# A change to a kernel

A Trainium2 kernel in Tile for eight cores. Each change is traced through the code before it is run; then its result is given, and at the end why.

## The inputs

From the reference program:

~~~python
kernel_name = 'mk_seq_preln_d1_jaxref_r4_321969'
~~~

The reference program's inputs, by name, type and shape, before any split over the cores:

~~~text
L0_attn_x: bfloat16 [1, 2048, 512]
L0_attn_Wq: bfloat16 [2048, 512]
L0_attn_Wk: bfloat16 [512, 512]
L0_attn_Wv: bfloat16 [512, 512]
L0_attn_Wo: bfloat16 [512, 2048]
L0_ffn_w_cls: bfloat16 [64, 512]
L0_ffn_bias: bfloat16 [64]
L0_ffn_w_gate_up: bfloat16 [32, 512, 512]
L0_ffn_w_down: bfloat16 [32, 256, 512]
~~~

## The kernel

This version passes the check below. Lines that stand in the diff are not repeated here, as marked.

~~~python
import numpy as np
import ml_dtypes
import concourse.bass as bass
from concourse import mybir
from concourse.kernels.custom_comms.mesh import (
    tile_mesh_allgather_device,
    tile_mesh_alltoall_device,
)
BF = mybir.dt.bfloat16
F32 = mybir.dt.float32
I32 = mybir.dt.int32
U32 = mybir.dt.uint32
AF = mybir.ActivationFunctionType
OP = mybir.AluOpType
AX = mybir.AxisListType
G8 = [list(range(8))]
KV = ("core_a", "core_b")
ALL = ("core_a", "core_b", "hbm")
S, D, HD = 2048, 512, 128
# ... lines 20 to 25 stand in the diff
        "L0_attn_Wk": (KV, None),
        "L0_attn_Wv": (KV, None),
        "L0_attn_Wo": (None, KV),
        "L0_ffn_w_gate_up": (ALL, None, None),
        "L0_ffn_w_down": (ALL, None, None),
    }
def bc(ap, axis, n):
    shape = list(ap.shape)
    shape[axis] = n
    return ap.broadcast_to(shape)
def _tables():
    inv = 1.0 / 10000.0 ** (np.arange(0, HD, 2, dtype=np.float32) / HD)
    t = np.arange(S, dtype=np.float32)
    fr = np.outer(t, inv).astype(np.float32)
    emb = np.concatenate([fr, fr], -1)
    cs = np.stack([np.cos(emb).T, np.sin(emb).T], 1)
    cs = cs.reshape(HD, 2, 2, HALF).transpose(2, 0, 1, 3)
    return np.ascontiguousarray(cs).astype(ml_dtypes.bfloat16)
def _consts():
    k = np.arange(128)
    ident = np.eye(128)
    rot = np.zeros((128, 128))
    for m in range(64):
        rot[m + 64, m] = -1.0
        rot[m, m + 64] = 1.0
# ... lines 51 to 74 stand in the diff
    hm_d = nc.inline_tensor(hm, name="half_tab")
    pid_s = SY.partition_id()
    pid_v = V.partition_id()
    with tc.tile_pool(name="sb", bufs=1) as sb, \
# ... lines 79 to 95 stand in the diff
        A.dma_start(out=wn[:, 2:6, :], in_=ins["L0_attn_Wq"][:, :].rearrange("(n p) d -> p n d", p=128))
        cs = sb.tile([128, 2, HALF], BF, name="cs")
        SY.dma_start(out=cs[:], in_=cs_d[bass.ds(pid_s % 2, 1)].rearrange("o d c t -> (o d) c t"))
        hm_t = sb.tile([128, 1], F32, name="hm_t")
        SY.dma_start(out=hm_t[:], in_=hm_d[bass.ds(pid_s, 1)].rearrange("o p f -> (o p) f"))
        won = sb.tile([128, 4, D], BF, name="won")
# ... lines 102 to 112 stand in the diff
        P.memset(zero[:], 0.0)
        acc = dr.tile([3072, D], BF, name="acc")
        accv = acc[:].rearrange("(n p) d -> p n d", p=128)
        for e in range(4):
            SY.dma_start(out=wgu[:, e], in_=ins["L0_ffn_w_gate_up"][e].rearrange("(k p) f -> p k f", p=128))
            SY.dma_start(out=wdn[:, e], in_=ins["L0_ffn_w_down"][e].rearrange("(k p) f -> p k f", p=128))
        for j in range(4):
            SY.dma_start(out=accv[:, j * 4:j * 4 + 4, :], in_=zero[:])
        ident = cst[:, 0:128]
        rot = cst[:, 128:256]
# ... lines 123 to 387 stand in the diff
                for f in range(2):
                    for k in range(4):
# ... lines 390 to 419 stand in the diff
~~~

## The check

Each version is built for the chip and then run in the instruction-level simulator with its race detector on. The run must end, and the outputs must be finite and agree with the reference within bounds. A version can fail by a data race, a semaphore race, a deadlock, NaN or inf, wrong values, a read of memory that it has not written, or a refusal by the build. The simulator fills memory that was never written with NaN and refuses most reads of bytes that still belong to an earlier tile. Tile gives a tile its slot at its first write; tiles of one tag take their slots in the order in which the code first writes them, while other ready work may be reordered; a deadlock over slots is found when the kernel is built.

## Change 1, to the kernel above

~~~diff
--- before.py
+++ after.py
@@ -20,6 +20,8 @@
 HALF = 1024
 NT = 8
 VE = 132
+XE = 544
+PE_ = 640
 def input_shard_spec():
     return {
         "L0_attn_Wq": (KV, None),
@@ -51,24 +53,27 @@
     caus = (k[None, :] >= k[:, None]).astype(np.float64)
     strict = (k[:, None] < k[None, :]).astype(np.float64)
     ones = np.ones((128, 128))
-    i32 = np.tile(np.arange(32)[None], (128, 1))
+    i32 = np.tile(np.repeat(np.arange(32), 4)[None], (128, 1))
     i8 = np.tile(np.arange(8)[None], (128, 1))
-    jj = np.tile(np.arange(16)[None], (128, 1))
-    c = np.concatenate([ident, rot, caus, strict, ones, i32, i8, jj], 1)
+    jj = np.tile(np.arange(16)[None] + 1, (128, 1))
+    pick = (k[:, None] // 4 == np.arange(32)[None]).astype(np.float64)
+    diag = np.tile((k[:, None] % 4 == np.arange(4)[None]).astype(np.float64), (1, 16))
+    c = np.concatenate([ident, rot, caus, strict, ones, i32, i8, jj, pick, diag], 1)
     return c.astype(ml_dtypes.bfloat16)
 def kernel(tc, ins, outs):
     nc = tc.nc
     V, A, P, T, SY = nc.vector, nc.scalar, nc.gpsimd, nc.tensor, nc.sync
     x = ins["L0_attn_x"][0]
     out = outs[0][0]
-    cst_d = nc.inline_tensor(_consts(), name="cst_tab")
+    cst_np = _consts()
+    cst_d = nc.inline_tensor(cst_np, name="cst_tab")
     cs_d = nc.inline_tensor(_tables(), name="rope_tab")
     f32c = np.zeros((128, 16), np.float32)
     f32c[:, 0] = np.arange(128)
     f32c[:, 1] = 1e-5
-    f32c[:, 2] = -0.5
+    f32c[:, 2] = 1e-6
     for c in range(8):
-        f32c[:, 8 + c] = 2048 + c * 128 + np.arange(128)
+        f32c[:, 8 + c] = 2048 + c * 128 + np.arange(128) + 128
     fc_d = nc.inline_tensor(f32c, name="f32_tab")
     hm = np.zeros((8, 128, 1), np.float32)
     hm[1::2] = 1.0
@@ -79,17 +84,21 @@
             tc.tile_pool(name="wk", bufs=2) as wk, \
             tc.tile_pool(name="dr", bufs=1, space=bass.MemoryType.DRAM) as dr, \
             tc.tile_pool(name="ps", bufs=1, space=bass.MemoryType.PSUM) as ps:
-        def bank(dtype=F32, tag="mm", bufs=3, shape=None):
-            n = 512 if dtype == F32 else 1024
-            return ps.tile(shape or [128, n], dtype, tag=tag, bufs=bufs, name=tag)
+        def bank(dtype=F32, shape=None):
+            if dtype == F32:
+                return ps.tile(shape or [128, 512], dtype, tag="mm", bufs=6, name="mm")
+            return ps.tile(shape or [128, 1024], dtype, tag="tr", bufs=2, name="tr")
+        def work(shape, dtype, name, bufs=3):
+            return wk.tile(shape, dtype, name=name, bufs=bufs)
+        A.preload_act_table_set("natural_log_exp_and_others")
         xt = sb.tile([128, NT, D], BF, name="xt")
         xh = x[bass.ds((pid_s % 2) * HALF, HALF), :].rearrange("(n p) d -> p n d", p=128)
-        cst = sb.tile([128, 5 * 128 + 56], BF, name="cst")
-        SY.dma_start(out=xt[:, 0:2, :], in_=xh[:, 0:2, :])
-        A.dma_start(out=cst[:], in_=cst_d[:, :])
-        SY.dma_start(out=xt[:, 2:8, :], in_=xh[:, 2:8, :])
+        cst = sb.tile([128, cst_np.shape[1]], BF, name="cst")
         fc = sb.tile([128, 16], F32, name="fc")
         A.dma_start(out=fc[:], in_=fc_d[:, :])
+        A.dma_start(out=cst[:], in_=cst_d[:, :])
+        for b in range(4):
+            SY.dma_start(out=xt[:, 2 * b:2 * b + 2, :], in_=xh[:, 2 * b:2 * b + 2, :])
         wn = sb.tile([128, 6, D], BF, name="wn")
         A.dma_start(out=wn[:, 0, :], in_=ins["L0_attn_Wk"][:, :])
         A.dma_start(out=wn[:, 1, :], in_=ins["L0_attn_Wv"][:, :])
@@ -102,11 +111,11 @@
         SY.dma_start(out=won[:], in_=ins["L0_attn_Wo"][:, :].rearrange("(n p) d -> p n d", p=128))
         wcn = sb.tile([64, D], BF, name="wcn")
         SY.dma_start(out=wcn[:], in_=ins["L0_ffn_w_cls"][:, :])
+        xo = sb.tile([128, 2, D], BF, name="xo")
+        for hh in range(2):
+            SY.dma_start(out=xo[:, hh, :], in_=x[bass.ds(pid_s * 128 + hh * HALF, 128), :])
         biasb = sb.tile([128, 64], BF, name="biasb")
         SY.dma_start(out=biasb[:], in_=bc(ins["L0_ffn_bias"][:].unsqueeze(0), 0, 128))
-        xo = sb.tile([128, 2, D], BF, name="xo")
-        for hh in range(2):
-            SY.dma_start(out=xo[:, hh, :], in_=x[bass.ds(pid_s * 128 + hh * HALF, 128), :])
         wgu = sb.tile([128, 4, 4, D], BF, name="wgu")
         wdn = sb.tile([128, 4, 2, D], BF, name="wdn")
         zero = sb.tile([128, 4, D], BF, name="zero")
@@ -123,265 +132,322 @@
         caus = cst[:, 256:384]
         strict = cst[:, 384:512]
         ones = cst[:, 512:640]
-        io32 = cst[:, 640:672]
-        io8 = cst[:, 672:680]
-        io16 = cst[:, 680:696]
-        identf = sb.tile([128, 128], F32, name="identf")
-        V.tensor_copy(identf[:], ident)
+        io32 = cst[:, 640:768]
+        io8 = cst[:, 768:776]
+        io16 = cst[:, 776:792]
+        pick = cst[:, 792:824]
+        diag = cst[:, 824:888].rearrange("p (c e) -> p c e", e=4)
         wT = sb.tile([128, 6, 4, 128], BF, name="wT")
-        for r in range(6):
-            pt = bank(BF, "tr", 2, [128, 4, 128])
+        def wtrans(r):
+            pt = bank(BF, [128, 4, 128])
             for k in range(4):
                 T.transpose(pt[:, k, :], wn[:, r, k * 128:(k + 1) * 128], ident)
             A.copy(wT[:, r], pt[:])
-        xnT = sb.tile([128, 4, HALF], BF, name="xnT")
-        def rstd_of(mv, n, tag):
-            ve = wk.tile([128, n], F32, name="ve" + tag)
-            rs = wk.tile([128, n], F32, name="rs" + tag)
-            P.tensor_scalar(ve[:], mv[:, :, 1], 1e-5, None, op0=OP.add)
-            P.tensor_tensor(rs[:], ve[:], bc(fc[:, 2:3], 1, n), op=OP.pow)
-            return rs
-        for b in range(4):
-            st = wk.tile([128, 2, 6], F32, name="st")
-            mv = wk.tile([128, 2, 2], F32, name="mv")
+        arena = sb.tile([128, 9, HALF], BF, name="arena")
+        xnT = arena[:, 0:4, :]
+        def ln1(b):
+            st = work([128, 2, 6], F32, "st", 2)
+            mv = work([128, 2, 2], F32, "mv", 2)
             for i in range(2):
                 V.bn_stats(st[:, i, :], xt[:, 2 * b + i, :])
                 V.bn_aggr(mv[:, i, :], st[:, i, :])
-            rs = rstd_of(mv, 2, "1")
+            rs = work([128, 2], F32, "rs", 2)
+            lv = work([128, 2], F32, "lv", 2)
+            A.activation(lv[:], mv[:, :, 1], AF.Ln, bias=fc[:, 1:2])
+            A.activation(rs[:], lv[:], AF.Exp, scale=-0.5)
             for i in range(2):
                 t = 2 * b + i
-                xn = wk.tile([128, D], BF, name="xn")
+                xn = work([128, D], BF, "xn")
                 V.tensor_scalar(xn[:], xt[:, t, :], mv[:, i, 0:1], rs[:, i:i + 1], op0=OP.subtract, op1=OP.mult)
-                pt = bank(BF, "tr", 2, [128, 4, 128])
+                pt = bank(BF, [128, 4, 128])
                 for k in range(4):
                     T.transpose(pt[:, k, :], xn[:, k * 128:(k + 1) * 128], ident)
-                (V.tensor_copy if t % 2 == 0 else A.copy)(xnT[:, :, t * 128:(t + 1) * 128], pt[:])
-        fT = sb.tile([128, 5, HALF], BF, name="fT")
+                A.copy(xnT[:, :, t * 128:(t + 1) * 128], pt[:])
+        fT = arena[:, 4:9, :]
         def proj(row, slot, hf):
             pq = bank()
             tok = slice(hf * 512, hf * 512 + 512)
             for k in range(4):
                 T.matmul(pq[:], lhsT=wT[:, row, k, :], rhs=xnT[:, k, tok], start=k == 0, stop=k == 3)
-            qb = wk.tile([128, 512], BF, name="qb")
+            qb = work([128, 512], BF, "qb")
             A.copy(qb[:], pq[:])
-            qc = wk.tile([128, 512], BF, name="qc")
-            qs = wk.tile([128, 512], BF, name="qs")
+            qc = work([128, 512], BF, "qc")
+            qs = work([128, 512], BF, "qs")
             V.tensor_tensor(qc[:], qb[:], cs[:, 0, tok], op=OP.mult)
             P.tensor_tensor(qs[:], qb[:], cs[:, 1, tok], op=OP.mult)
             pr = bank()
             T.matmul(pr[:], lhsT=ident, rhs=qc[:], start=True, stop=False)
             T.matmul(pr[:], lhsT=rot, rhs=qs[:], start=False, stop=True)
-            r = wk.tile([128, 512], BF, name="rr")
+            r = work([128, 512], BF, "rr")
             A.activation(r[:], pr[:], AF.Relu, scale=-1.0)
-            e = wk.tile([128, 512], BF, name="ee")
+            e = work([128, 512], BF, "ee")
             A.activation(e[:], r[:], AF.Exp, scale=-1.0)
             V.scalar_tensor_tensor(fT[:, slot, tok], pr[:], 1.0, e[:], op0=OP.add, op1=OP.max)
-        for hf in range(2):
-            proj(0, 0, hf)
         ve = sb.tile([128, NT, VE], BF, name="vext")
-        V.memset(ve[:, :, 128:VE], 1.0)
+        P.memset(ve[:, :, 128:VE], 1.0)
         kf = sb.tile([128, NT, 128], BF, name="kf")
-        for b in range(2):
+        pre = sb.tile([128, NT + 1, VE], F32, name="pre")
+        P.memset(pre[:, 0, :], 0.0)
+        def vproj(b):
             pv = bank(shape=[128, 4, 128])
             for i in range(4):
                 t = 4 * b + i
                 for k in range(4):
                     T.matmul(pv[:, i, :], lhsT=xnT[:, k, t * 128:(t + 1) * 128], rhs=wT[:, 1, k, :], start=k == 0, stop=k == 3)
             A.copy(ve[:, 4 * b:4 * b + 4, 0:128], pv[:])
-            pt = bank(BF, "tr", 2, [128, 4, 128])
+        def kstate(b):
+            pt = bank(BF, [128, 4, 128])
             for i in range(4):
                 t = 4 * b + i
                 T.transpose(pt[:, i, :], fT[:, 0, t * 128:(t + 1) * 128], ident)
             V.tensor_copy(kf[:, 4 * b:4 * b + 4, :], pt[:])
-        pre = sb.tile([128, NT + 1, VE], F32, name="pre")
-        V.memset(pre[:, 0, :], 0.0)
-        for c0 in range(0, NT, 3):
-            dl = bank(shape=[128, 3, VE])
-            for t in range(c0, min(c0 + 3, NT)):
-                T.matmul(dl[:, t - c0, :], lhsT=kf[:, t, :], rhs=ve[:, t, :], start=True, stop=True)
-                V.tensor_tensor(pre[:, t + 1, :], dl[:, t - c0, :], pre[:, t, :], op=OP.add)
+            for c0 in range(4 * b, 4 * b + 4, 2):
+                dl = bank(shape=[128, 2, VE])
+                for t in range(c0, c0 + 2):
+                    T.matmul(dl[:, t - c0, :], lhsT=kf[:, t, :], rhs=ve[:, t, :], start=True, stop=True)
+                for t in range(c0, c0 + 2):
+                    V.tensor_tensor(pre[:, t + 1, :], dl[:, t - c0, :], pre[:, t, :], op=OP.add)
+        wtrans(0)
+        ln1(0)
+        ln1(1)
+        wtrans(1)
+        proj(0, 0, 0)
+        ln1(2)
+        ln1(3)
+        vproj(0)
+        proj(0, 0, 1)
+        kstate(0)
+        vproj(1)
+        wtrans(2)
+        kstate(1)
         st_mine = sb.tile([128, VE], BF, name="st_mine")
         V.tensor_copy(st_mine[:], pre[:, NT, :])
         st_all = sb.tile([128, 8, VE], BF, name="st_all")
         tile_mesh_allgather_device(tc, st_all[:], st_mine[:], "R P F -> S P R F", replica_groups=G8)
         for h in range(4):
-            for hf in range(2):
-                proj(2 + h, 1 + h, hf)
+            if h:
+                wtrans(2 + h)
+            proj(2 + h, 1 + h, 0)
         woT = sb.tile([128, 4, D], BF, name="woT")
         for h in range(4):
-            pt = bank(BF, "tr", 2, [128, 4, 128])
+            pt = bank(BF, [128, 4, 128])
             for o in range(4):
                 T.transpose(pt[:, o, :], won[:, o, h * 128:(h + 1) * 128], ident)
             A.copy(woT[:, h, :].rearrange("p (o c) -> p o c", o=4), pt[:])
-        wcT = sb.tile([128, 4, 64], F32, name="wcT")
-        pt = bank(BF, "tr", 2, [128, 4, 64])
+        wcT = sb.tile([128, 4, 64], BF, name="wcT")
+        pt = bank(BF, [128, 4, 64])
         for k in range(4):
             T.transpose(pt[:, k, :], wcn[:, k * 128:(k + 1) * 128], ident[0:64, 0:64])
-        A.copy(wcT[:], pt[:])
+        V.tensor_copy(wcT[:], pt[:])
+        wwc = sb.tile([128, 4, 64], BF, name="wwc")
+        pw = bank(shape=[128, 5, 64])
+        for h in range(4):
+            for o in range(4):
+                T.matmul(pw[:, h, :], lhsT=won[:, o, h * 128:(h + 1) * 128], rhs=wcT[:, o, :], start=o == 0, stop=o == 3)
+        for k in range(4):
+            T.matmul(pw[:, 4, :], lhsT=ones, rhs=wcT[:, k, :], start=k == 0, stop=k == 3)
+        V.tensor_copy(wwc[:], pw[:, 0:4, :])
+        rwc = sb.tile([128, 64], F32, name="rwc")
+        V.tensor_copy(rwc[:], pw[:, 4, :])
         sinit = sb.tile([128, VE], BF, name="sinit")
         sview = st_all[:].rearrange("p (g h) f -> p g h f", h=2)
         V.tensor_scalar(sinit[:], sview[:, bass.ds(pid_v // 2, 1), 0, :].rearrange("p o f -> p (o f)"), hm_t[:], None, op0=OP.mult)
         scb = sb.tile([128, NT, VE], BF, name="scb")
-        V.tensor_tensor(scb[:], pre[:, 0:NT, :], bc(sinit[:].unsqueeze(1), 1, NT), op=OP.add)
-        part = sb.tile([128, NT, D], BF, name="part")
-        for c in range(NT):
+        for c in range(0, NT, 2):
+            V.tensor_tensor(scb[:, c:c + 2, :], pre[:, c:c + 2, :], bc(sinit[:].unsqueeze(1), 1, 2), op=OP.add)
+        part = sb.tile([128, NT, PE_], BF, name="part")
+        pms, ots = {}, {}
+        def score(c):
             tok = slice(c * 128, (c + 1) * 128)
-            sc = scb[:, c, :]
             pscore = bank(shape=[128, 4, 128])
             T.matmul(pscore[:], lhsT=fT[:, 0, tok], rhs=fT[:, 1:5, tok], start=True, stop=True)
-            pm = wk.tile([128, 4, 128], BF, name="pm")
-            V.tensor_tensor(pm[:], pscore[:], bc(caus.unsqueeze(1), 1, 4), op=OP.mult)
-            num = ps.tile([128, 4, 256], F32, tag="num", bufs=1, name="num")
+            pms[c] = work([128, 4, 128], BF, "pm")
+            V.tensor_tensor(pms[c][:], pscore[:], bc(caus.unsqueeze(1), 1, 4), op=OP.mult)
+        def attend(c):
+            tok = slice(c * 128, (c + 1) * 128)
+            den = bank(shape=[128, 4, 128])
+            num = bank(shape=[128, 4, 128])
+            T.matmul(den[:], lhsT=bc(scb[:, c, 128:129], 1, 128), rhs=fT[:, 1:5, tok], start=True, stop=False)
+            T.matmul(den[:], lhsT=ones, rhs=pms[c][:], start=False, stop=True)
+            T.matmul(num[:], lhsT=scb[:, c, 0:128], rhs=fT[:, 1:5, tok], start=True, stop=False)
+            T.matmul(num[:], lhsT=ve[:, c, 0:128], rhs=pms[c][:], start=False, stop=True)
+            lnd = work([128, 4, 128], F32, "lnd")
+            A.activation(lnd[:], den[:], AF.Ln, bias=fc[:, 2:3])
+            rec = work([128, 4, 128], F32, "rec")
+            A.activation(rec[:], lnd[:], AF.Exp, scale=-1.0)
+            ots[c] = work([128, 4, 128], BF, "oT")
+            V.tensor_tensor(ots[c][:], num[:], rec[:], op=OP.mult)
+        def outproj(c):
+            po = bank()
+            pl = ps.tile([128, 64], F32, tag="tr", bufs=2, name="pl")
             for h in range(4):
-                T.matmul(num[:, h, 0:129], lhsT=fT[:, 1 + h, tok], rhs=sc[:, 0:129], start=True, stop=False)
-                T.matmul(num[:, h, 0:129], lhsT=pm[:, h, :], rhs=ve[:, c, 0:129], start=False, stop=True)
-            den = wk.tile([128, 4], F32, name="den")
-            V.tensor_scalar(den[:], num[:, :, 128], 1e-6, None, op0=OP.add)
-            rec = wk.tile([128, 4], F32, name="rec")
-            V.reciprocal(rec[:], den[:])
-            ob = wk.tile([128, 4, 128], BF, name="ob")
-            V.tensor_tensor(ob[:], num[:, :, 0:128], bc(rec[:].unsqueeze(2), 2, 128), op=OP.mult)
-            pt = bank(BF, "tr", 2, [128, 4, 128])
-            for h in range(4):
-                T.transpose(pt[:, h, :], ob[:, h, :], ident)
-            oT = wk.tile([128, 4, 128], BF, name="oT")
-            A.copy(oT[:], pt[:])
-            po = bank()
-            for h in range(4):
-                T.matmul(po[:], lhsT=oT[:, h, :], rhs=woT[:, h, :], start=h == 0, stop=h == 3)
-            (V.tensor_copy if c % 2 == 0 else A.copy)(part[:, c, :], po[:])
-        got = sb.tile([128, 8, D], BF, name="got")
+                T.matmul(po[:], lhsT=ots[c][:, h, :], rhs=woT[:, h, :], start=h == 0, stop=h == 3)
+                T.matmul(pl[:], lhsT=ots[c][:, h, :], rhs=wwc[:, h, :], start=h == 0, stop=h == 3)
+            A.copy(part[:, c, 0:512], po[:])
+            V.tensor_copy(part[:, c, 512:640].bitcast(F32), pl[:])
+        score(0)
+        for c in range(NT):
+            if c < 4:
+                proj(2 + c, 1 + c, 1)
+            if c + 1 < NT:
+                score(c + 1)
+            attend(c)
+            if c:
+                outproj(c - 1)
+            if c == 5:
+                xoT = sb.tile([128, 2, 4, 128], BF, name="xoT")
+                px_ = bank(shape=[128, 2, 64])
+                for hh in range(2):
+                    pt = bank(BF, [128, 4, 128])
+                    for k in range(4):
+                        T.transpose(pt[:, k, :], xo[:, hh, k * 128:(k + 1) * 128], ident)
+                    A.copy(xoT[:, hh], pt[:])
+                    for k in range(4):
+                        T.matmul(px_[:, hh, :], lhsT=xoT[:, hh, k, :], rhs=wcT[:, k, :], start=k == 0, stop=k == 3)
+                xlog = sb.tile([128, 2, 64], F32, name="xlog")
+                V.tensor_copy(xlog[:], px_[:])
+        outproj(NT - 1)
+        it8 = sb.tile([128, 8, 64], BF, name="it8")
+        P.tensor_copy(it8[:], bc(io8.unsqueeze(2), 2, 64))
+        hit = sb.tile([128, 8, 16, 4], BF, name="hit")
+        for e in range(4):
+            P.tensor_copy(hit[:, :, :, e], bc(io16.unsqueeze(1), 1, 8))
+        got = sb.tile([128, 8, PE_], BF, name="got")
         tile_mesh_alltoall_device(tc, got[:], part[:], replica_groups=G8)
         gv = got[:].rearrange("p (g h) f -> p g h f", h=2)
+        lraw = sb.tile([128, 2, 64], F32, name="lraw")
+        lsum = sb.tile([128, 2, 64], F32, name="lsum")
+        V.tensor_reduce(lsum[:], gv[:, :, :, 512:640].bitcast(F32).rearrange("p g h e -> p h e g"), axis=AX.X, op=OP.add)
+        V.tensor_tensor(lraw[:], lsum[:], xlog[:], op=OP.add)
         x1 = sb.tile([128, 2, D], F32, name="x1")
-        xn2 = sb.tile([128, 2, D], BF, name="xn2")
-        st = wk.tile([128, 2, 6], F32, name="st")
-        mv = wk.tile([128, 2, 2], F32, name="mv")
+        st = wk.tile([128, 2, 6], F32, name="st2")
+        mv = wk.tile([128, 2, 2], F32, name="mv2")
+        rs = wk.tile([128, 2], F32, name="rs2")
+        nmr = wk.tile([128, 2], F32, name="nmr")
+        lc = sb.tile([128, 2, 64], F32, name="lc")
         for hh in range(2):
             px = bank()
             T.matmul(px[:], lhsT=ident, rhs=xo[:, hh, :], start=True, stop=False)
             for g in range(4):
-                T.matmul(px[:], lhsT=ident, rhs=gv[:, g, hh, :], start=False, stop=g == 3)
+                T.matmul(px[:], lhsT=ident, rhs=gv[:, g, hh, 0:512], start=False, stop=g == 3)
             V.bn_stats(st[:, hh, :], px[:])
             A.copy(x1[:, hh, :], px[:])
             V.bn_aggr(mv[:, hh, :], st[:, hh, :])
-        rs = rstd_of(mv, 2, "2")
-        xn2f = sb.tile([128, 2, D], F32, name="xn2f")
-        xn2T = sb.tile([128, 2, 4, 128], F32, name="xn2T")
-        plog = bank(shape=[128, 2, 64])
-        for hh in range(2):
-            V.tensor_scalar(xn2f[:, hh, :], x1[:, hh, :], mv[:, hh, 0:1], rs[:, hh:hh + 1], op0=OP.subtract, op1=OP.mult)
-            P.tensor_copy(xn2[:, hh, :], xn2f[:, hh, :])
-            pt = bank(shape=[128, 4, 128])
-            for k in range(4):
-                T.transpose(pt[:, k, :], xn2f[:, hh, k * 128:(k + 1) * 128], identf[:])
-            (V.tensor_copy if hh == 0 else A.copy)(xn2T[:, hh], pt[:])
-            for k in range(4):
-                T.matmul(plog[:, hh, :], lhsT=xn2T[:, hh, k, :], rhs=wcT[:, k, :], start=k == 0, stop=k == 3)
+            nm = wk.tile([128, 1], F32, name="nm")
+            V.tensor_scalar(nm[:], mv[:, hh, 0:1], -1.0, None, op0=OP.mult)
+            V.scalar_tensor_tensor(lc[:, hh, :], rwc[:], nm[:], lraw[:, hh, :], op0=OP.mult, op1=OP.add)
+        lnv = wk.tile([128, 2], F32, name="lnv")
+        A.activation(lnv[:], mv[:, :, 1], AF.Ln, bias=fc[:, 1:2])
+        A.activation(rs[:], lnv[:], AF.Exp, scale=-0.5)
         nmx = wk.tile([128, 2], F32, name="nmx")
-        V.tensor_reduce(nmx[:], plog[:], axis=AX.X, op=OP.max, negate=True)
-        sc_ = sb.tile([128, 2, 64], F32, name="sc_")
+        V.tensor_reduce(nmx[:], lc[:], axis=AX.X, op=OP.max, negate=True)
+        V.tensor_tensor(nmr[:], nmx[:], rs[:], op=OP.mult)
+        ex = sb.tile([128, 2, 64], F32, name="ex")
         ssum = wk.tile([128, 2], F32, name="ssum")
         for hh in range(2):
-            A.activation(sc_[:, hh, :], plog[:, hh, :], AF.Exp, bias=nmx[:, hh:hh + 1], accum_out=ssum[:, hh:hh + 1])
-        srec = wk.tile([128, 2], F32, name="srec")
-        V.reciprocal(srec[:], ssum[:])
-        V.tensor_tensor(sc_[:], sc_[:], bc(srec[:].unsqueeze(2), 2, 64), op=OP.mult)
+            A.activation(ex[:, hh, :], lc[:, hh, :], AF.Exp, scale=rs[:, hh:hh + 1], bias=nmr[:, hh:hh + 1], accum_out=ssum[:, hh:hh + 1])
         sel = sb.tile([128, 2, 64], F32, name="sel")
-        V.tensor_tensor(sel[:], sc_[:], bc(biasb[:].unsqueeze(1), 1, 2), op=OP.add)
         m8 = wk.tile([128, 2, 8], F32, name="m8")
         rep = sb.tile([128, 2, 64], F32, name="rep")
         for hh in range(2):
+            V.scalar_tensor_tensor(sel[:, hh, :], biasb[:], ssum[:, hh:hh + 1], ex[:, hh, :], op0=OP.mult, op1=OP.add)
             V.max(m8[:, hh, :], sel[:, hh, :])
             V.match_replace(rep[:, hh, :], m8[:, hh, :], sel[:, hh, :], -1e30)
+        msend = sb.tile([128, 8, 2, 4], BF, name="msend")
+        V.tensor_tensor(msend[:].rearrange("p s h e -> p h s e"), rep[:, :, 0:32].rearrange("p h (s e) -> p h s e", e=4),
+                        sel[:, :, 0:32].rearrange("p h (s e) -> p h s e", e=4), op=OP.not_equal)
+        mrecv = sb.tile([128, 8, 8], BF, name="mrecv")
+        tile_mesh_alltoall_device(tc, mrecv[:], msend[:].rearrange("p s h e -> p s (h e)"), replica_groups=G8)
         msk = sb.tile([128, 2, 64], F32, name="msk")
         V.tensor_tensor(msk[:], rep[:], sel[:], op=OP.not_equal)
         wsel = sb.tile([128, 2, 64], F32, name="wsel")
-        V.tensor_tensor(wsel[:], sc_[:], msk[:], op=OP.mult)
+        V.tensor_tensor(wsel[:], ex[:], msk[:], op=OP.mult)
         ws = wk.tile([128, 2, 2], F32, name="ws")
         V.tensor_reduce(ws[:], wsel[:].rearrange("p a (b c) -> p a b c", b=2), axis=AX.X, op=OP.add)
         wt_ = wk.tile([128, 2], F32, name="wt_")
         V.tensor_tensor(wt_[:], ws[:, :, 0], ws[:, :, 1], op=OP.add)
-        V.tensor_scalar(wt_[:], wt_[:], 1e-20, None, op0=OP.add)
+        V.scalar_tensor_tensor(wt_[:], ssum[:], 1e-20, wt_[:], op0=OP.mult, op1=OP.add)
         wr = wk.tile([128, 2], F32, name="wr")
         V.reciprocal(wr[:], wt_[:])
-        V.tensor_scalar(wr[:], wr[:], 1.5, None, op0=OP.mult)
         wz = wk.tile([128, 2], F32, name="wz")
         V.tensor_tensor(wz[:], ws[:, :, 1], wr[:], op=OP.mult)
+        V.tensor_scalar(wz[:], wz[:], 1.5 * 1.5, 1.5, op0=OP.mult, op1=OP.add)
         gsc = wk.tile([128, 2], F32, name="gsc")
-        V.scalar_tensor_tensor(gsc[:], wz[:], 1.0, wr[:], op0=OP.add, op1=OP.mult)
-        gt = sb.tile([128, 2, 32], F32, name="gt")
-        V.tensor_tensor(gt[:], wsel[:, :, 0:32], bc(gsc[:].unsqueeze(2), 2, 32), op=OP.mult)
-        gsend = sb.tile([128, 8, 2, 4], BF, name="gsend")
-        for hh in range(2):
-            V.scalar_tensor_tensor(
-                gsend[:, :, hh, :], gt[:, hh, :].rearrange("p (s e) -> p s e", e=4), 1e-30,
-                msk[:, hh, 0:32].rearrange("p (s e) -> p s e", e=4), op0=OP.max, op1=OP.mult)
-        grecv = sb.tile([128, 8, 8], BF, name="grecv")
-        tile_mesh_alltoall_device(tc, grecv[:], gsend[:].rearrange("p s h e -> p s (h e)"), replica_groups=G8)
-        xall = dr.tile([2, 8, 128, D], BF, name="xall")
+        V.tensor_tensor(gsc[:], wz[:], wr[:], op=OP.mult)
+        xn2 = sb.tile([128, 2, XE], BF, name="xn2")
+        V.tensor_tensor(xn2[:, :, 512:544], wsel[:, :, 0:32], bc(gsc[:].unsqueeze(2), 2, 32), op=OP.mult)
+        for hh in range(2):
+            V.tensor_scalar(xn2[:, hh, 0:512], x1[:, hh, :], mv[:, hh, 0:1], rs[:, hh:hh + 1], op0=OP.subtract, op1=OP.mult)
+        warm = wk.tile([128, 2], F32, name="warm")
+        A.activation(warm[:], ssum[:], AF.Silu)
+        xall = dr.tile([2, 8, 128, XE], BF, name="xall")
         tile_mesh_allgather_device(
             tc, xall[:].rearrange("n r p d -> p r n d"), xn2[:], "R p n d -> S p R n d", replica_groups=G8)
-        grj = grecv[:].rearrange("p r (h e) -> p h r e", h=2)
-        gj = sb.tile([128, 16, 4], BF, name="gj")
-        V.tensor_copy(gj[:].rearrange("p (h r) e -> p h r e", h=2), grj)
-        mj = sb.tile([128, 16, 4], BF, name="mj")
-        V.tensor_scalar(mj[:], gj[:], 0.0, None, op0=OP.is_gt)
+        grj = mrecv[:].rearrange("p r (h e) -> p h r e", h=2)
+        off = sb.tile([128, 16, 4], F32, name="off")
+        V.tensor_scalar(off[:].rearrange("p (h r) e -> p h r e", h=2), grj, -4096.0, 4096.0, op0=OP.mult, op1=OP.add)
         ppos = bank(shape=[128, 16, 4])
-        T.matmul(ppos[:], lhsT=strict, rhs=mj[:], start=True, stop=False)
+        T.matmul(ppos[:], lhsT=strict, rhs=grj, start=True, stop=False)
         for j in range(15):
-            T.matmul(ppos[:, j + 1:16, :], lhsT=ones, rhs=bc(mj[:, j, :].unsqueeze(1), 1, 15 - j), start=False, stop=j == 14)
-        off = sb.tile([128, 64], F32, name="off")
-        mjf = mj[:].rearrange("p j e -> p (j e)")
-        V.tensor_scalar(off[:], mjf, -4096.0, 4096.0, op0=OP.mult, op1=OP.add)
+            src = mrecv[:, j % 8, (j // 8) * 4:(j // 8) * 4 + 4]
+            T.matmul(ppos[:, j + 1:16, :], lhsT=ones, rhs=bc(src.unsqueeze(1), 1, 15 - j), start=False, stop=j == 14)
         posi = sb.tile([128, 64], I32, name="posi")
-        V.tensor_tensor(posi[:], ppos[:].rearrange("p j e -> p (j e)"), off[:], op=OP.add)
+        V.tensor_tensor(posi[:], ppos[:].rearrange("p j e -> p (j e)"), off[:].rearrange("p j e -> p (j e)"), op=OP.add)
         ai = sb.tile([128, 64], I32, name="ai")
         bi = sb.tile([128, 64], I32, name="bi")
-        V.tensor_scalar(ai[:], posi[:], 3, None, op0=OP.arith_shift_right)
-        V.tensor_scalar(bi[:], posi[:], 7, None, op0=OP.bitwise_and)
+        V.tensor_scalar(bi[:], posi[:], 5, None, op0=OP.arith_shift_right)
+        V.tensor_scalar(ai[:], posi[:], 31, None, op0=OP.bitwise_and)
         ab = sb.tile([128, 64], BF, name="ab")
         bb = sb.tile([128, 64], BF, name="bb")
+        V.tensor_copy(bb[:], bi[:])
         V.tensor_copy(ab[:], ai[:])
-        V.tensor_copy(bb[:], bi[:])
-        A1 = sb.tile([128, 64, 32], BF, name="A1")
-        B1 = sb.tile([128, 64, 4, 8], BF, name="B1")
-        V.tensor_tensor(B1[:, :, 3, :], bc(bb[:].unsqueeze(2), 2, 8), bc(io8.unsqueeze(1), 1, 64), op=OP.is_equal)
-        V.tensor_scalar(B1[:, :, 1, :], B1[:, :, 3, :], fc[:, 0:1], None, op0=OP.mult)
-        V.tensor_tensor(B1[:, :, 2, :], B1[:, :, 3, :], bc(gj[:].rearrange("p j e -> p (j e)").unsqueeze(2), 2, 8), op=OP.mult)
-        hi64 = sb.tile([128, 16, 4], BF, name="hi64")
-        V.tensor_copy(hi64[:], bc(io16.unsqueeze(2), 2, 4))
-        V.tensor_tensor(B1[:, :, 0, :], B1[:, :, 3, :], bc(hi64[:].rearrange("p j e -> p (j e)").unsqueeze(2), 2, 8), op=OP.mult)
-        V.tensor_tensor(A1[:], bc(ab[:].unsqueeze(2), 2, 32), bc(io32.unsqueeze(1), 1, 64), op=OP.is_equal)
-        psl = bank(shape=[128, 4, 4, 8])
+        oh = sb.tile([128, 8, 64], BF, name="oh")
+        B1 = sb.tile([128, 2, 8, 64], BF, name="B1")
+        A1 = sb.tile([128, 16, 32, 4], BF, name="A1")
+        V.tensor_tensor(oh[:], bc(bb[:].unsqueeze(1), 1, 8), it8[:], op=OP.is_equal)
+        V.tensor_tensor(B1[:, 0], oh[:], hit[:].rearrange("p b j e -> p b (j e)"), op=OP.mult)
+        V.tensor_scalar(B1[:, 1], oh[:], fc[:, 0:1], None, op0=OP.mult)
+        abj = ab[:].rearrange("p (j e) -> p j e", e=4)
+        for j0 in range(0, 16, 4):
+            V.tensor_tensor(A1[:, j0:j0 + 4], bc(abj[:, j0:j0 + 4, :].unsqueeze(2), 2, 32),
+                            bc(io32.rearrange("p (a e) -> p a e", e=4).unsqueeze(1), 1, 4), op=OP.is_equal)
+        psl = bank(shape=[128, 16, 4])
         for j in range(16):
-            T.matmul(psl[:], lhsT=A1[:, 4 * j:4 * j + 4, :], rhs=B1[:, 4 * j:4 * j + 4], start=j == 0, stop=j == 15)
-        sl = sb.tile([128, 4, 2, 4], F32, name="sl")
+            T.matmul(psl[:], lhsT=A1[:, j].rearrange("p a e -> p (a e)"), rhs=B1[:, :, :, 4 * j:4 * j + 4].rearrange("p v b e -> p (v b) e"),
+                     start=j == 0, stop=j == 15)
+        slm = sb.tile([128, 2, 2, 4, 4], BF, name="slm")
+        V.tensor_tensor(slm[:].rearrange("p v h q e -> p (v h q) e"), psl[:], diag, op=OP.mult)
+        pslot = bank(shape=[128, 2, 2, 4])
+        for q in range(4):
+            T.matmul(pslot[32 * q:32 * q + 32], lhsT=pick, rhs=slm[:, :, :, q, :], start=True, stop=True)
+        sl = sb.tile([128, 2, 8], F32, name="sl")
+        V.tensor_copy(sl[:], pslot[:].rearrange("p v h e -> p v (h e)"))
+        tokf = sb.tile([128, 8], F32, name="tokf")
+        V.scalar_tensor_tensor(tokf[:], sl[:, 0, :], 128.0, sl[:, 1, :], op0=OP.mult, op1=OP.add)
+        gidx = sb.tile([128, 8], U32, name="gidx")
+        V.tensor_scalar(gidx[:], tokf[:], -128.0, 0.0, op0=OP.add, op1=OP.max)
+        unu = sb.tile([128, 8], F32, name="unu")
+        V.scalar_tensor_tensor(unu[:], tokf[:], 64.0, fc[:, 8:16], op0=OP.is_lt, op1=OP.mult)
+        sidx = sb.tile([128, 8], U32, name="sidx")
+        V.scalar_tensor_tensor(sidx[:], tokf[:], -128.0, unu[:], op0=OP.add, op1=OP.add)
+        xflat = xall[:].rearrange("n r p d -> (n r p) d")
+        xgs = {}
         for e in range(4):
-            for bq in range(4):
-                src = psl[32 * e:32 * e + 32, e].rearrange("p v (h b) -> p h v b", h=2)[:, :, :, bq]
-                (V.tensor_copy if bq % 2 == 0 else A.copy)(sl[32 * bq:32 * bq + 32, e], src)
-        tokf = sb.tile([128, 8], F32, name="tokf")
-        slv = sl[:].rearrange("p e h v -> p (e h) v")
-        V.scalar_tensor_tensor(tokf[:], slv[:, :, 0], 128.0, slv[:, :, 1], op0=OP.mult, op1=OP.add)
-        gidx = sb.tile([128, 8], U32, name="gidx")
-        V.tensor_copy(gidx[:], tokf[:])
-        unu = sb.tile([128, 8], F32, name="unu")
-        V.tensor_scalar(unu[:], slv[:, :, 3], -1.0, 1.0, op0=OP.mult, op1=OP.add)
-        V.tensor_tensor(unu[:], unu[:], fc[:, 8:16], op=OP.mult)
-        sidx = sb.tile([128, 8], U32, name="sidx")
-        V.tensor_tensor(sidx[:], tokf[:], unu[:], op=OP.add)
-        xflat = xall[:].rearrange("n r p d -> (n r p) d")
+            for hh in range(2):
+                xg = wk.tile([128, XE], BF, name="xg", bufs=8)
+                i = 4 * hh + e
+                P.indirect_dma_start(out=xg[:], out_offset=None, in_=xflat, in_offset=bass.IndirectOffsetOnAxis(ap=gidx[:, i:i + 1], axis=0))
+                xgs[e, hh] = xg
         for e in range(4):
-            xgT = wk.tile([128, 4, 256], BF, name="xgT")
+            xgT = work([128, 4, 256], BF, "xgT")
+            sg_ = work([128, 2], F32, "sgate")
             for hh in range(2):
-                xg = wk.tile([128, D], BF, name="xg", bufs=4)
-                i = 2 * e + hh
-                P.indirect_dma_start(out=xg[:], out_offset=None, in_=xflat, in_offset=bass.IndirectOffsetOnAxis(ap=gidx[:, i:i + 1], axis=0))
-                pt = bank(BF, "tr", 2, [128, 4, 128])
+                xg = xgs[e, hh]
+                pt = bank(BF, [128, 4, 128])
                 for k in range(4):
                     T.transpose(pt[:, k, :], xg[:, k * 128:(k + 1) * 128], ident)
                 V.tensor_copy(xgT[:, :, hh * 128:hh * 128 + 128], pt[:])
+                V.tensor_copy(sg_[:, hh:hh + 1], xg[:, bass.ds(pid_v * 4 + (512 + e), 1)])
             pgu = []
             for gu in range(2):
                 pg = bank(shape=[128, 2, 256])
@@ -390,30 +456,30 @@
                         c0 = gu * 256 + f * 128
                         T.matmul(pg[:, f, :], lhsT=wgu[:, e, k, c0:c0 + 128], rhs=xgT[:, k, :], start=k == 0, stop=k == 3)
                 pgu.append(pg)
-            sg = wk.tile([128, 2, 256], BF, name="sg")
+            sg = work([128, 2, 256], BF, "sg")
             A.activation(sg[:], pgu[0][:], AF.Silu)
-            act = wk.tile([128, 2, 256], BF, name="act")
+            act = work([128, 2, 256], BF, "act")
             V.tensor_tensor(act[:], pgu[1][:], sg[:], op=OP.mult)
             for hh in range(2):
-                i = 2 * e + hh
+                i = 4 * hh + e
                 py = bank()
                 for f in range(2):
                     T.matmul(py[:], lhsT=act[:, f, hh * 128:hh * 128 + 128], rhs=wdn[:, e, f, :], start=f == 0, stop=f == 1)
-                yb = wk.tile([128, D], BF, name="yb")
-                A.activation(yb[:], py[:], AF.Copy, scale=sl[:, e, hh, 2:3])
+                yb = work([128, D], BF, "yb", 4)
+                A.activation(yb[:], py[:], AF.Copy, scale=sg_[:, hh:hh + 1])
                 P.indirect_dma_start(
                     out=acc[:], out_offset=bass.IndirectOffsetOnAxis(ap=sidx[:, i:i + 1], axis=0),
                     in_=yb[:], in_offset=None, compute_op=OP.add)
-        yr = sb.tile([128, 8, 2, D], BF, name="yr")
+        yr = arena[:, 0:8, :].rearrange("p s (n d) -> p s n d", n=2)
         tile_mesh_alltoall_device(
-            tc, yr[:], acc[0:2048].rearrange("(n s p) d -> p s n d", n=2, s=8), "R p S n d -> S p R n d", replica_groups=G8)
+            tc, yr, acc[0:2048].rearrange("(n s p) d -> p s n d", n=2, s=8), "R p S n d -> S p R n d", replica_groups=G8)
         fin = sb.tile([128, 2, D], BF, name="fin")
         for hh in range(2):
             pf = bank()
             for r in range(8):
                 T.matmul(pf[:], lhsT=ident, rhs=yr[:, r, hh, :], start=r == 0, stop=r == 7)
             V.tensor_tensor(fin[:, hh, :], pf[:], x1[:, hh, :], op=OP.add)
-        fall = sb.tile([128, 8, 2, D], BF, name="fall")
-        tile_mesh_allgather_device(tc, fall[:], fin[:], "R p n d -> S p R n d", replica_groups=G8)
+        fall = wgu[:].rearrange("p a (b c) d -> p (a b) c d", b=2)
+        tile_mesh_allgather_device(tc, fall, fin[:], "R p n d -> S p R n d", replica_groups=G8)
         for hh, q in ((0, SY), (1, A)):
             q.dma_start(out=out[hh * HALF:(hh + 1) * HALF, :].rearrange("(r p) d -> p r d", p=128), in_=fall[:, :, hh, :])
~~~

### Trace

1. The hunks in order.
   - Constants: `XE = 544`, `PE_ = 640`; `cst` grows to 888 columns (`i32` repeated by 4, `jj` + 1, `pick`, `diag`); `fc` column 2 becomes 1e-6 and columns 8..15 gain 128.
   - Pools: tag "mm" has 6 buffers and "tr" has 2; `work` is added; an activation table is preloaded; loads are reordered.
   - Front: `arena` holds `xnT` and `fT`; rstd goes through Ln and Exp; `wtrans`, `ln1`, `vproj` and `kstate` are interleaved.
   - Attention: transposed numerator, broadcast denominator, logits carried in `part[:, c, 512:640]`.
   - Router: logits from `lraw`, unnormalised softmax, masks in `msend`, gates in `xn2[:, :, 512:544]`.
   - Dispatch: new one-hot layout, `pslot`, and eight gathers issued first. `yr` aliases `arena` and `fall` aliases `wgu`.

2. Constant offsets. 640+128=768, +8=776, +16=792, +32=824, +64=888. The slices `io32`, `io8`, `io16`, `pick` and `diag` match these, and the tile takes `cst_np.shape[1]`. This closes.

3. PSUM: 6 + 2 = 8 banks, the full 8. `pl` also uses tag "tr" and is 256 bytes. Can the slots lock? In a middle trip c=2 the order is pq, pr, pscore(3), den, num, po and pl. `pms[3]` is written while `pms[2]` is live, so two of three slots are held. `ots[1]` is read by `outproj(1)` after `ots[2]` is written, again two of three. At c=5 `px_` is first written after one set of four transposes and needs no later "mm" slot. In an expert trip `pgu` holds two banks, then `py` takes one at a time. `xg` has eight buffers for eight gathers. No cycle appears.

4. Accumulation groups. The Trainium skill's PSUM page says a starting matmul clears the written-bits of its whole bank in the quadrants it writes. `den` and `num` are open in separate banks, and so are `po` and `pl`. In `pw`, each of the five groups ends before the next starts. In `dl`, each group is a single matmul. `pslot` writes quadrant q in trip q, with the start partitions 0, 32, 64, 96 that the TensorE page lists. All use the full 128 rows, so no two row tiles meet in a bank.

5. Front order. `proj(0, 0, 0)` reads `xnT` tokens 0..511, written by `ln1(0)` and `ln1(1)`, and row 0 of `wT` from `wtrans(0)`. `vproj(0)` follows `wtrans(1)`. `kstate(1)` follows `proj(0, 0, 1)` and `vproj(1)`. Heads h=1..3 get `wtrans(2 + h)`, and row 2 comes earlier. Is second-half q ready when chunk 4 is scored? `score(4)` is called at c=3, after `proj(5, 4, 1)` in that same trip. The line `if c < 4:` stands before `score(c + 1)`, which closes it.

6. Attention algebra. `pm` is [key, head, query] with `caus` keeping key ≤ query. `num` uses `lhsT=scb[:, c, 0:128]` and `lhsT=ve[:, c, 0:128]`, giving [value, head, query], which is the `oT` that `outproj` needs as lhsT. `den` broadcasts column 128 of `scb` over 128 output partitions and adds `ones`ᵀ`pm`, so every partition holds the denominator. Features are max(1+x, exp(-relu(-x))), positive, so Ln receives a positive argument plus 1e-6. Each PSUM operation on VectorE has one PSUM input.

7. Logits. `wwc` is, for head h, the sum over o of `won[:, o, h block]`ᵀ `wcT[:, o, :]`, that is [head channel, expert]; `xlog` adds the x part. `rwc` is the column sum of the router weights on all partitions. `lc = rwc * (-mean) + lraw`, and Exp takes scale `rs` and bias -max·rs. That is the earlier normalised logit. `wwc` is rounded to bf16, while the earlier code rounded the partial output to bf16; the error sizes are alike, but a close top-8 choice can flip. This remains a small risk.

8. Bitcast. `part[:, c, 512:640].bitcast(F32)` starts at byte 1024 of a 1280-byte row, aligned to 4, and holds 64 floats. `lsum` reads `gv` the same way, as [128, 2, 64, 4] reduced over g into F32. Do halves of floats, seen as bf16 by the transfer, count as NaN? The transfer copies bytes without a cast, and no engine reads those columns as bf16: `gv[:, g, hh, 0:512]` stops before them. Whether the simulator tests a copied bf16 for NaN is not printed.

9. Softmax scaling. `sel = bias * ssum + ex` is the old `sel` times `ssum`, so the top eight are unchanged. Old gate factor: (1.5·w1/w + 1)·1.5/w. New: `wz` = 2.25·w1/w + 1.5, times 1/w. These are equal, and the 1e-20 term is scaled by `ssum`.

10. Dispatch positions. `mrecv[:, j % 8, (j // 8) * 4:...]` is source r=j%8, half h=j//8, the order of `grj`. `ppos` is [128,16,4] while `grj` is [128,2,8,4]; the element order agrees and both hold 64 columns. Would the builder demand equal shapes? No printed line answers, so it counts as a residual risk. Unselected tokens get +4096: `bi` ≥ 128 matches no value 0..7, and at most 191 is exact in bf16.

11. Slots. pos = 32·b + a. A1 is one-hot on a with columns (a e); B1 rows (v b) hold j+1 and p. `diag` keeps e equal on both sides; `pick` sums k//4 == a. With b = 4h+q the result lands at row 32q+a, half h, so the slot is 128h+32q+a = pos. Values ≤ 127 stay exact in `slm`. Trial: pos=70 gives b=2, a=6, row 70, half 0. Correct.

12. Indices. `tokf` = 128(j+1)+p, or 0 for an empty slot. Empty: `gidx` = max(-128, 0) = 0, `sidx` = -128 + 2048 + 128i + p + 128 = 2048+128i+p, at most 3071. Used: both are `tokf` - 128, from 0 to 2047. `i = 4 * hh + e` matches `sl`'s (h e) order. Does an empty slot's nonzero gate matter? Its row lies past 2047, and `acc[0:2048]` alone is sent on. Those upper rows are not zeroed by the printed loop before or after the change; the added value differs, but the access is the same.

13. Gate column. `pid_v * 4 + (512 + e)` runs to 543, inside 544. `xall` and `xn2` both carry XE, `xn2[:, :, 512:544]` is written before the allgather, and the row j·128+p agrees with `xflat`.

14. Aliases. `yr` takes 8·1024 elements of `arena`'s 9·1024, and `fall` takes all 8192 of `wgu`. Could a peer write `arena` while this core still reads it? A peer reaches the last alltoall only after the `xn2` allgather, which needs this core's attention finished. For `fall`, a sender first needs every core's `yr` contribution, which follows that core's scatters and thus its `wgu` reads. Local accesses are tracked on one tile. This closes by data flow.

15. Remaining: P instructions touch only SBUF and DRAM. `warm` is written and never read, which harms nothing. SBUF totals stay far below 208 KiB.

16. Weighing. No certain fault was found. The riskiest new access is the remote write into `arena` and `wgu`, closed by the alltoall and allgather data flow of step 14. Residual doubt lies in the unequal matmul shape, float halves carried as bf16, and router rounding. The forecast is a pass.

Verdict before the run: it passes the check (chance of passing: 75 in 100).

### Result

The version produced NaN or inf.

~~~text
concourse.bass_interp.WorkerFailure: Worker process crashed during simulation: 1 (exit code 1), 7 (exit code 1)
Worker 1 raised bass_rust.NonfiniteError: part_556 has 39 nan elements, 0.047607421875%
(The other workers' errors are in this exception's `raised`, and on stderr.)
~~~

## Trying a fix

Step 8 left this open. The message names `part_556` and 39 NaN elements, 0.047607421875%. That makes 81920 elements, which is 128 partitions times `PE_` = 640: one chunk of `part`, counted as bf16. The change stores `pl` through `part[:, c, 512:640].bitcast(F32)`, so 64 of those columns are low halves of floats. Their bits are arbitrary mantissa bits. About one in 256 of 128 * 64 = 8192 such halves has the bf16 exponent all ones, which predicts 32, near the 39. The floats are finite; their halves, read by the alltoall as bf16, are not. The repair must supply genuine bf16 numbers in the same 128 columns without dropping to a single bf16 rounding. A rounded value plus its rounded remainder does so, independent of how the collective treats a bitcast view. The only other bitcast is the matching read in `lsum`.

~~~diff
--- before.py
+++ after.py
@@ -285,5 +285,6 @@
                 T.matmul(pl[:], lhsT=ots[c][:, h, :], rhs=wwc[:, h, :], start=h == 0, stop=h == 3)
             A.copy(part[:, c, 0:512], po[:])
-            V.tensor_copy(part[:, c, 512:640].bitcast(F32), pl[:])
+            V.tensor_copy(part[:, c, 512:576], pl[:])
+            V.tensor_tensor(part[:, c, 576:640], pl[:], part[:, c, 512:576], op=OP.subtract)
         score(0)
         for c in range(NT):
@@ -318,5 +319,8 @@
         lraw = sb.tile([128, 2, 64], F32, name="lraw")
         lsum = sb.tile([128, 2, 64], F32, name="lsum")
-        V.tensor_reduce(lsum[:], gv[:, :, :, 512:640].bitcast(F32).rearrange("p g h e -> p h e g"), axis=AX.X, op=OP.add)
+        llow = sb.tile([128, 2, 64], F32, name="llow")
+        V.tensor_reduce(lsum[:], gv[:, :, :, 512:576].rearrange("p g h e -> p h e g"), axis=AX.X, op=OP.add)
+        V.tensor_reduce(llow[:], gv[:, :, :, 576:640].rearrange("p g h e -> p h e g"), axis=AX.X, op=OP.add)
+        V.tensor_tensor(lsum[:], lsum[:], llow[:], op=OP.add)
         V.tensor_tensor(lraw[:], lsum[:], xlog[:], op=OP.add)
         x1 = sb.tile([128, 2, D], F32, name="x1")
~~~

Every column of `part` now holds a finite bf16 number, so no half of a float is tested. Value plus remainder keeps about sixteen significant bits, far finer than the bf16 rounding already in `wwc`. The subtraction has one PSUM input, and `llow` adds 512 bytes per partition. No PSUM bank or slot is added. The code after the alltoall has not yet been simulated, so a wrong top-8 choice or a fault in the dispatch may still show; a pass is likelier. Chance of passing: 77 in 100.

The patched version passed the check.

The run confirms that, with rounded value and remainder in the 128 columns, the check passes; the patched version was not run on a chip. The patch removes the mismatch between `part`'s type and its contents, giving up exact fp32 logits in transit. It only quiets the simulator's finiteness check: the floats were restored intact by the matching bitcast, so it mends no fault that a chip would meet. "The repair must supply genuine bf16 numbers" is too strong: nothing printed rules out carrying the float bits under another type.

## Why change 1 failed

The check fails a version on NaN, and a tile declared `[128, NT, PE_], BF` has its elements tested as bf16 where it is read without a bitcast, as through `part[:]`, although no engine computes on those halves. The message does not name the instruction; the alltoall that takes `part[:]` is the likely one. Before the change `part` held rounded `po`, and the logits came from F32 tiles after the transfer.

On a chip only the checker objects: the transfer has no cast, and `gv[:, :, :, 512:640].bitcast(F32)` restores the floats.

The trace in hindsight. Step 8 went wrong. It asked "Do halves of floats, seen as bf16 by the transfer, count as NaN?", answered that "The transfer copies bytes without a cast, and no engine reads those columns as bf16", and added that whether the simulator tests this "is not printed". It then weighed that open question as if a copy would not be tested. It never estimated how many low halves would match a NaN pattern, though a hit was nearly certain; step 16 left it as residual doubt.

Step 10's doubt about unequal matmul shapes (`ppos[:]` against `grj`) is settled for the simulator: the patched version leaves those lines alone and passed.

Step 7's small risk of a flipped top-8 choice did not make the check fail: the patched version carries each partial logit as two bf16 numbers and passed.

Step 15's "far below 208 KiB" is also wrong. With every tag and buffer counted, the printed SBUF tiles add up to about 205 KiB per partition. That did not cause the failure: the patched version adds `llow` to that total and passed.

To carry over. When float bits are packed into a bf16 tile that a transfer takes under its bf16 type, count how many low halves match NaN patterns, because the simulator's finiteness check goes by the dtype of the view through which the bytes are read; a rounded bf16 value plus its rounded bf16 remainder passed here.
